# A change to a kernel

A Trainium2 kernel in raw Bass. Each change is traced through the code before it is run; then its result is given, and at the end why.

## The inputs

The reference program's inputs, by name, type and shape:

~~~text
L0_attn_a_hidden_states: float32 [16, 1024, 256]
L0_attn_a_Wq: float32 [256, 256]
L0_attn_a_Wk: float32 [256, 256]
L0_attn_a_Wv: float32 [256, 256]
L0_attn_a_Wb: float32 [256, 4]
L0_attn_a_conv_q_w: float32 [256, 4]
L0_attn_a_conv_k_w: float32 [256, 4]
L0_attn_a_conv_v_w: float32 [256, 4]
L0_attn_a_local_w: float32 [256, 7]
L0_attn_a_mid_w: float32 [256, 25]
L0_attn_a_r_w1: float32 [312, 624]
L0_attn_a_r_b1: float32 [624]
L0_attn_a_r_w2: float32 [624, 16]
L0_attn_a_r_b2: float32 [16]
L0_attn_a_mix_w: float32 [4, 64]
L0_attn_a_onorm_w: float32 [64]
L0_attn_a_Wo: float32 [256, 256]
L0_attn_b_w_qkv: float32 [768, 256]
L0_attn_b_w_out: float32 [256, 256]
L0_ffn_slot_init: float32 [64, 256]
L0_ffn_slot_scale: float32 [64, 1]
L0_ffn_w1: float32 [128, 512]
L0_ffn_b1: float32 [128]
L0_ffn_w2: float32 [64, 128]
L0_ffn_b2: float32 [64]
L0_ffn_gru_wih: float32 [768, 256]
L0_ffn_gru_whh: float32 [768, 256]
L0_ffn_gru_bih: float32 [768]
L0_ffn_gru_bhh: float32 [768]
L0_ffn_wv: float32 [256, 256]
L0_ffn_bv: float32 [256]
L0_ffn_wo: float32 [256, 256]
L0_ffn_bo: float32 [256]
L0_ffn_tau: float32 [1]
~~~

## The kernel

This version passes the check below. Parts that the changes do not touch are left out, as marked.

~~~python
from collections import namedtuple
from contextlib import ExitStack
import numpy as np
import concourse.bass as bass
from concourse import mybir
ALU = mybir.AluOpType
ACT = mybir.ActivationFunctionType
AX = mybir.AxisListType
F32 = mybir.dt.float32
BF16 = mybir.dt.bfloat16
P = 128
SEQS, L, D = 16, 1024, 256
# ... lines 13 to 55 left out
    for here, after in zip(nums, nums[1:] + [None]):
# ... lines 57 to 59 left out
def setup(nc, w, k, ps, s, ones_rows):
    with ExitStack() as tmp:
# ... lines 62 to 86 left out
        with nc.Block() as block:
            @block.sync
            def _(sp):
                loads = [
# ... lines 91 to 105 left out
                    (k.ident, w["ident"]), (b_raw[:, 0:4 * P], w["identb"]),
# ... lines 107 to 140 left out
            def _(dve):
# ... lines 142 to 153 left out
                nc.vector.tensor_copy(k.identb[:], b_raw[:, 0:4 * P]).then_inc(s.prepared, 1)
# ... lines 155 to 209 left out
    clear(nc, s)
def norm_statistics(nc, k, s, settle, x, u):
    pair = slice(2 * u, 2 * u + 2)
    for t in (2 * u, 2 * u + 1):
        last = nc.vector.bn_stats(k.stats[:, t, :], x[:, t, :])
    settle(last)
    for t in (2 * u, 2 * u + 1):
        last = nc.vector.bn_aggr(k.mv[:, t, :], k.stats[:, t, :])
    settle(last)
    nc.vector.tensor_scalar(k.negm[:, pair], k.mv[:, pair, 0], -1.0, None, ALU.mult).then_inc(s.var, 1)
    nc.vector.tensor_scalar(k.vare[:, pair], k.mv[:, pair, 1], EPS, None, ALU.add).then_inc(s.var, 1)
def inverse_deviations(nc, k, s, pool):
    for u in range(T // 2):
        pair = slice(2 * u, 2 * u + 2)
        pool.wait_ge(s.var, 2 * (u + 1))
        nc.gpsimd.tensor_tensor(k.rstd[:, pair], k.vare[:, pair], k.mhalf[:, 0:2], ALU.pow).then_inc(s.rstd, 1)
        pool.wait_ge(s.rstd, 2 * u + 1)
        nc.gpsimd.tensor_tensor(k.shift[:, pair], k.rstd[:, pair], k.negm[:, pair], ALU.mult).then_inc(s.rstd, 1)
def normalise_tile(nc, k, x, t):
    return nc.scalar.activation(k.xn[:, t, 0:D], x[:, t, :], ACT.Identity, bias=k.shift[:, t:t + 1],
                                scale=k.rstd[:, t:t + 1])
def normalise(nc, k, s, act, x):
    for t in range(T):
        act.wait_ge(s.rstd, 2 * (t // 2 + 1))
        normalise_tile(nc, k, x, t)
def add_with_statistics(nc, k, s, dve, settle, out, base=None):
    for u in range(T // 2):
        dve.wait_ge(s.out, u + 1)
# ... lines 238 to 243 stand in the diff
            for i in range(BANK // P):
                last = nc.tensor.transpose(ps[:, 4 + HALVES * n + a, i * P:(i + 1) * P],
                                           k.xn[:, n * (BANK // P) + i, a * P:(a + 1) * P], k.ident[:])
            last.then_inc(s.xn_turned, 1)
def turn_normed_act(nc, k, ps, s, act):
    for n in range(NB):
        act.wait_ge(s.xn_turned, HALVES * n + 1)
        nc.scalar.activation(k.xnT[:, 0, n * BANK:(n + 1) * BANK], ps[:, 4 + HALVES * n, :], ACT.Copy).then_inc(s.xn0, 1)
def turn_normed_dve(nc, k, ps, s, dve):
    for n in range(NB):
        dve.wait_ge(s.xn_turned, HALVES * n + 2)
        nc.vector.tensor_copy(k.xnT[:, 1, n * BANK:(n + 1) * BANK], ps[:, 4 + HALVES * n + 1, :]).then_inc(s.xn1, 1)
def first_norm(nc, k, ps, s, io):
    with nc.Block() as block:
        @block.scalar
        def _(act):
            for t in range(T):
                act.wait_ge(s.rstd, 2 * (t // 2 + 1))
                normalise_tile(nc, k, k.x0, t).then_inc(s.next_normed, 1)
            turn_normed_act(nc, k, ps, s, act)
        @block.vector
        def _(dve):
            settle = chain_of(dve, s.dve)
            dve.wait_ge(io.loaded, 16)
            for u in range(T // 2):
                norm_statistics(nc, k, s, settle, k.x0, u)
            turn_normed_dve(nc, k, ps, s, dve)
        @block.gpsimd
# ... lines 272 to 287 left out
    block_a, product, X, _ = substitution_tensors(m)
# ... lines 289 to 297 left out
def project_and_convolve(nc, k, m, rep, pre, A, bounce, ps, s, io):
# ... lines 299 to 307 left out
    with nc.Block() as block:
        @block.gpsimd
        def _(pool):
            nc.gpsimd.memset(pre[:, :, :, 0:3], 0.0).then_inc(s.padded, 1)
            pool.wait_ge(s.padded, 1)
            nc.gpsimd.memset(rep[:, :, 0:PAD + SHIFTS - 1], 0.0).then_inc(s.padded, 1)
            X = substitution_tensors(m)[2]
            pool.wait_ge(s.sums, 1)
            nc.gpsimd.memset(X, 0.0).then_inc(s.unit, 1)
            pool.wait_ge(s.unit, 1)
            nc.gpsimd.memset(X.rearrange("p i j -> p (i j)")[:, 0:CHUNK * CHUNK:CHUNK + 1], 1.0).then_inc(s.unit, 1)
        @block.sync
        def _(sp):
            sp.wait_ge(s.padded, 2)
            sp.wait_ge(s.silu, 2 * HALVES)
            for sh in range(SHIFTS):
                for g in range(P // CG):
                    sp.dma_start(rep[CG * sh:CG * (sh + 1), g::P // CG, PAD + sh:PAD + L],
                                 vT[CG * g:CG * (g + 1), :, 0:L - sh]).then_inc(s.rep, 16)
            sp.wait_ge(s.a, T)
            for b in range(BLOCKS):
                part = slice(CHUNK * b, CHUNK * (b + 1))
                sp.dma_start(bounce[0, b].rearrange("g r c -> r g c"),
                             by_blocks(A, P)[part, :, part]).then_inc(s.blocks_out, 16)
            sp.wait_ge(s.rep, 16 * SHIFTS * (P // CG))
            sp.wait_ge(s.blocks_out, 16 * BLOCKS)
            block_a = substitution_tensors(m)[0]
            sp.wait_ge(s.turned, T)
            sp.dma_start(block_a, bounce[0].rearrange("b g r c -> (b g) r c")).then_inc(s.blocks, 16)
# ... lines 337 to 342 stand in the diff
                for u in range(T // 2):
                    if i == 1:
                        pe.wait_ge(s.tm, u + 1)
                    for j in range(2):
                        for a in range(HALVES):
                            last = nc.tensor.transpose(ps[:, u, j * D + a * P:j * D + (a + 1) * P],
                                                       outs[i][:, a, (2 * u + j) * P:(2 * u + j + 1) * P], k.ident[:])
                    last.then_inc(s.turned, 1)
            def sums_of_squares(i):
                for a in range(HALVES):
                    pe.wait_ge(s.squared, HALVES * i + a + 1)
                    for t in range(T):
                        first = SS[i].start + t * H + 2 * a
                        last = nc.tensor.matmul(ps[:, AB, first:first + 2], sq[i][:, a, t * P:(t + 1) * P], k.ones2[:],
                                                start=False, stop=True, skip_group_check=True)
                last.then_inc(s.sums, 1)
            for i, w in enumerate((k.wk, k.wv, k.wq)):
                for a in range(HALVES):
                    for n in range(NB):
                        u = (i * HALVES + a) * NB + n
                        if u >= 4:
                            pe.wait_ge(s.pre, u - 3)
                        for c in range(HALVES):
                            last = nc.tensor.matmul(ps[:, u % 4, :], w[:, c, a * P:(a + 1) * P],
                                                    k.xnT[:, c, n * BANK:(n + 1) * BANK],
                                                    start=(c == 0), stop=(c == HALVES - 1))
                        last.then_inc(s.proj, 1)
            for t in range(T):
                for c in range(HALVES):
                    last = nc.tensor.matmul(ps[:, AB, t * H:(t + 1) * H], k.xnT[:, c, t * P:(t + 1) * P],
                                            k.wb[:, c, :], start=(t == 0 and c == 0), stop=(c == HALVES - 1),
                                            skip_group_check=True)
            last.then_inc(s.beta, 1)
            pe.wait_ge(s.tanh, 1)
            sums_of_squares(0)
            pe.wait_ge(s.pre, 3 * HALVES * NB)
            for u in range(T // 2):
                if u == 3:
                    pe.wait_ge(s.a, 2)
                for j in range(2):
                    t = 2 * u + j
                    for h in range(H):
                        part = slice(DH * (h % 2), DH * (h % 2) + DH)
                        kt = m.kT[part, h // 2, t * P:(t + 1) * P]
                        col = (2 * j + h // 2) * P
                        last = nc.tensor.matmul(ps[:, GRAM[u] + h % 2, col:col + P], kt, kt,
# ... lines 389 to 397 stand in the diff
                for a in halves:
                    for n in range(NB):
                        u = (i * HALVES + a) * NB + n
                        act.wait_ge(s.proj, u + 1)
                        if i == 2:
                            act.wait_ge(s.conv, a + 1)
                        nc.scalar.activation(pre[:, i % 2, a, 3 + n * BANK:3 + (n + 1) * BANK], ps[:, u % 4, :],
                                             ACT.Copy).then_inc(s.pre, 1)
            def silu(i, halves=range(HALVES)):
                for a in halves:
                    act.wait_ge(s.conv, HALVES * i + a + 1)
                    nc.scalar.activation(outs[i][:, a, :], acc[:, a, :], ACT.Silu).then_inc(s.silu, 1)
            def square(i):
                act.wait_ge(s.silu, HALVES * (2 * i + 1))
                for a in range(HALVES):
                    nc.scalar.activation(sq[i][:, a, :], outs[2 * i][:, a, :], ACT.Square).then_inc(s.squared, 1)
            def first_tap(i, a):
                act.wait_ge(s.padded, 1)
                if i == 0:
                    act.wait_ge(io.stored, 16 * NB)
                act.wait_ge(s.pre, (i * HALVES + a + 1) * NB)
                if i:
                    act.wait_ge(s.silu, HALVES * (i - 1) + a + 1)
                nc.scalar.activation(acc[:, a, :], pre[:, i % 2, a, 0:L], ACT.Copy,
                                     scale=k.cw[:, TAPS[i], a, 0:1]).then_inc(s.tap, 1)
            def to_token_major(i, dst):
                for u in range(T // 2):
                    act.wait_ge(s.turned, i * (T // 2) + u + 1)
                    nc.scalar.activation(dst[:, 2 * u:2 * u + 2, :].rearrange("p t d -> p (t d)"), ps[:, u, :],
# ... lines 427 to 487 left out
def long_convolutions(nc, k, m, rep, TT, bounce, ps, s):
# ... lines 489 to 496 left out
    with nc.Block() as block:
# ... lines 498 to 514 left out
                    left = CHUNK * (b % 2)
                    sp.dma_start(by_blocks(Xd, 2 * CHUNK)[rows(b), :, left:left + CHUNK],
                                 bounce[1, b].rearrange("g r c -> r g c")).then_inc(s.inverse_in, 16)
                sp.dma_start(by_blocks(TT, P)[rows(b), :, rows(b)],
                             bounce[2, b].rearrange("g r c -> r g c")).then_inc(s.inverse_in, 16)
            sp.wait_ge(s.inverse_in, 16 * (2 * BLOCKS - 1))
        @block.tensor
        def _(pe):
            for u, (c, a, n) in enumerate(units):
                steps, base = ((MID_STEPS, 0), (LOCAL_STEPS, MID_STEPS))[c]
                if u >= 4:
                    pe.wait_ge(s.evac, u - 3)
                for j in range(steps):
                    for g in range(P // CG):
                        gg = a * (P // CG) + g
                        last = nc.tensor.matmul(
                            ps[CG * g:CG * (g + 1), u % 4, :], k.stack[:, (base + j) * GROUPS + gg, :],
                            rep[:, gg, PAD + n * BANK - SHIFTS * j:PAD + (n + 1) * BANK - SHIFTS * j],
                            start=(j == 0), stop=(j == steps - 1))
                last.then_inc(s.conv, 1)
                if u % 4 == 3:
                    c = u // 4
                    pe.wait_ge(s.evac, u + 1)
                    for v in range(T // 2):
                        if c:
                            pe.wait_ge(s.tm, v + 1)
                        for j in range(2):
                            for aa in range(HALVES):
                                last = nc.tensor.transpose(
# ... lines 544 to 549 stand in the diff
            for c, dst in enumerate((m.mid_tm, m.local_tm)):
                for u in range(4 * c, 4 * c + 4):
                    a, n = units[u][1:]
                    act.wait_ge(s.conv, u + 1)
                    nc.scalar.activation(out_cm(a, n * BANK, BANK), ps[:, u % 4, :].rearrange("p (r d) -> p r d", d=D),
                                         ACT.Copy).then_inc(s.evac, 1)
                    if u == 4:
                        act.wait_ge(s.summed, 1)
                        act.wait_ge(s.tm, T // 2)
                        nc.scalar.activation(m.ev[:], m.mid_tm, ACT.Square).then_inc(s.square, 1)
                if c:
                    act.wait_ge(s.inverse_out, 32)
                for v in range(T // 2):
                    act.wait_ge(s.turned, c * (T // 2) + v + 1)
                    nc.scalar.activation(dst[:, 2 * v:2 * v + 2, :].rearrange("p t d -> p (t d)"),
                                         ps[:, 4 + v, :], ACT.Copy).then_inc(s.tm, 1)
        @block.vector
        def _(dve):
            settle = chain_of(dve, s.dve)
            substitute(nc, dve, settle, m, range(EARLY_COLUMNS, CHUNK - 1)).then_inc(s.inverse, 1)
            dve.wait_ge(s.inverse, 1)
            nc.vector.tensor_copy(XT, X.rearrange("p i j -> p j i")).then_inc(s.inverse, 1)
            early = early_features(m)
            for i, path in enumerate((m.v_tm, m.mid_tm)):
                dve.wait_ge(s.square, i + 1)
                nc.vector.tensor_reduce(early[:, :, 3 - i, :], m.ev[:].rearrange("p t (h d) -> p t h d", h=H), AX.X, ALU.add)\
                    .then_inc(s.summed, 1)
                nc.vector.tensor_reduce(early[:, :, 1 - i, :], path.rearrange("p t (h d) -> p t h d", h=H), AX.X, ALU.add)
            dve.wait_ge(s.summed, 2)
# ... lines 579 to 584 left out
def delta_rule(nc, k, m, A, TT, ps, s):
# ... lines 586 to 589 left out
    KSU, O, ST, KQ, AT_T, L5, L6 = 0, 1, 2, (3, 4), 5, 6, 7
    with ExitStack() as tmp:
# ... lines 592 to 597 left out
        S = sb("dr_s", [P, HALVES, P])
# ... lines 599 to 603 left out
        def bank(b, n, first=0):
            return ps[:, b, first:first + H * n].rearrange("p (h n) -> p h n", h=H)
        y5, x10, t01 = bank(L5, C), bank(L5, C, H * C), bank(L5, HALF, 2 * H * C)
        squares = sb("dr_squares", [P, 2, 4, D])
        with_delta = A[:, 0:4, :].rearrange("p (b t) (n d) -> p b (t n) d", b=2, d=D)
        paths = [m.local_tm, m.mid_tm, m.v_tm]
        def feature_sums(first, src, t, n):
            return nc.vector.tensor_reduce(m.feats[:, t, first * H:(first + n) * H].rearrange("p (n h) -> p n h", h=H),
                                           src.rearrange("p n (h d) -> p n h d", h=H), AX.X, ALU.add)
        at, y6, t6 = bank(AT_T, P), bank(L6, HALF), bank(AT_T, HALF)
        steps = [[step - lag for lag in LAGS] for step in range(T + LAGS[-1])]
        with nc.Block() as block:
            @block.gpsimd
            def _(pool):
                nc.gpsimd.memset(AT5[:], 0.0).then_inc(s.zeroed, 1)
                nc.gpsimd.memset(Z[:], 0.0).then_inc(s.zeroed, 1)
                nc.gpsimd.memset(S[:], 0.0).then_inc(s.zeroed, 1)
                for t0, _, _, _, _, t in steps:
                    if t0 < T:
                        if t0 >= 2:
                            pool.wait_ge(s.summed, t0 - 1)
                        for n, (i, j) in enumerate(((0, 1), (0, 2), (1, 2))):
                            nc.gpsimd.tensor_tensor(squares[:, t0 % 2, 1 + n, :], paths[i][:, t0, :], paths[j][:, t0, :],
                                                    ALU.mult).then_inc(s.products, 1)
                    if t >= 0:
                        pool.wait_ge(s.o_out, t + 1)
                        if t >= 2:
                            pool.wait_ge(s.d_summed, t - 1)
                        for n in range(3):
                            nc.gpsimd.tensor_tensor(with_delta[:, t % 2, 1 + n, :], m.delta_tm[:, t, :], paths[n][:, t, :],
                                                    ALU.mult).then_inc(s.d_products, 1)
# ... lines 635 to 640 stand in the diff
                            pe.wait_ge(s.attn, 2 * t)
                        for h in range(H):
                            rows = slice(DH * (h % 2), DH * (h % 2) + DH)
                            last = nc.tensor.matmul(ps[:, KQ[h % 2], h * P:(h + 1) * P], m.kT[rows, h // 2, t * P:(t + 1) * P],
                                                    m.qT[rows, h // 2, t * P:(t + 1) * P],
                                                    start=(h < 2), stop=True, skip_group_check=True)
                        last.then_inc(s.kq, 1)
                        if t:
                            pe.wait_ge(s.state, 2 * t)
                        for a in range(HALVES):
                            last = nc.tensor.matmul(ps[:, KSU, a * P:(a + 1) * P], m.kT[:, a, t * P:(t + 1) * P], S[:, a, :],
                                                    start=(a == 0), stop=True, skip_group_check=True)
                        last.then_inc(s.ks, 1)
                    if t0 < T:
                        if t4 > 0:
                            pe.wait_ge(s.t6, t4)
                        elif t0 > 0:
                            pe.wait_ge(s.at6, t0)
                        for h in range(H):
                            last = nc.tensor.transpose(at[:, h], tile(A, t0)[:, h], k.ident[:])
                        last.then_inc(s.at_ps, 1)
                    if t >= 0:
                        if t:
                            pe.wait_ge(s.o_out, t)
                        for a in range(HALVES):
# ... lines 666 to 671 stand in the diff
                        if t2 > 0:
                            pe.wait_ge(s.x10, t2)
                            pe.wait_ge(s.t01, t2)
                            pe.wait_ge(s.t23, t2)
                        for h in range(H):
                            last = nc.tensor.matmul(y5[:, h], AT5[:, t1 % 2, h, :], Xd[:, t1 * H + h, 0:C],
                                                    start=(h == 0), stop=True, skip_group_check=True)
                        last.then_inc(s.y5_ps, 1)
                    if t >= 0:
                        pe.wait_ge(s.r, t + 1)
                        pe.wait_ge(s.t6, t + 1)
                        for h in range(H):
                            last = nc.tensor.matmul(ps[:, KSU, D + h * DH:D + (h + 1) * DH], TT[:, t, h * P:(h + 1) * P],
                                                    r[:, b, h * DH:(h + 1) * DH], start=False, stop=True,
                                                    skip_group_check=True)
# ... lines 687 to 692 stand in the diff
                        for h in range(H):
                            last = nc.tensor.matmul(t01[:, h], Z[:, t2 % 2, h, :],
                                                    tile(TT, t2)[:, h].rearrange("p (b n) -> p b n", n=C)[:, 1::2],
                                                    start=False, stop=True, skip_group_check=True)
                        last.then_inc(s.x_ps, 1)
                    if t >= 0:
                        pe.wait_ge(s.u, t + 1)
                        if t < T - 1:
                            for a in range(HALVES):
                                last = nc.tensor.matmul(ps[:, ST, a * P:(a + 1) * P], m.k_tm[:, t, a * P:(a + 1) * P],
                                                        u[:, b, a * P:(a + 1) * P], start=(t == 0 and a == 0), stop=False,
                                                        skip_group_check=True)
                            last.then_inc(s.s_ps, 1)
                        pe.wait_ge(s.attn, 2 * (t + 1))
                        for h in range(H):
                            last = nc.tensor.matmul(ps[:, O, h * DH:(h + 1) * DH], attnT[:, b, h * P:(h + 1) * P],
                                                    u[:, b, h * DH:(h + 1) * DH], start=False, stop=True,
                                                    skip_group_check=True)
                        last.then_inc(s.o, 1)
                    if 0 <= t3 < T:
                        pe.wait_ge(s.x10, t3 + 1)
                        pe.wait_ge(s.at6, t3 + 1)
                        if t3:
                            pe.wait_ge(s.y6, t3)
                        for h in range(H):
                            last = nc.tensor.matmul(y6[LOW, h], AT6[:, t3 % 4, h, :], Xd[TOP, t3 * H + h, :],
                                                    start=(h == 0), stop=True, skip_group_check=True)
                        last.then_inc(s.y6_ps, 1)
                    if 0 <= t4 < T:
                        pe.wait_ge(s.y6, t4 + 1)
                        pe.wait_ge(s.t23, t4 + 1)
                        pe.wait_ge(s.at6, min(t0 + 1, T))
                        if t4:
                            pe.wait_ge(s.t6, t4)
                        for h in range(H):
# ... lines 728 to 733 stand in the diff
                dve.wait_ge(s.zeroed, 3)
                def sum_with_delta(t):
                    dve.wait_ge(s.d_products, 3 * (t + 1))
                    dve.wait_ge(s.d_square, t + 1)
                    feature_sums(9, m.delta_tm[:, t:t + 1, :], t, 1)
                    feature_sums(10, with_delta[:, t % 2], t, 4).then_inc(s.d_summed, 1)
                for t0, t1, t2, t3, t4, t in steps:
                    b = t % 2
                    if t >= 0:
                        dve.wait_ge(s.ks, t + 1)
                        settle(nc.vector.tensor_tensor(r[:, b, :].rearrange("p (h d) -> p h d", h=H),
                                                       ps[:, KSU, 0:D].rearrange("p (h d) -> p h d", h=H),
                                                       bc(m.negd[:, t * H:(t + 1) * H], DH), ALU.mult))
                        nc.vector.tensor_tensor(r[:, b, :], r[:, b, :], m.ev[:, t, :], ALU.add).then_inc(s.r, 1)
                        for odd in range(2):
                            nc.vector.tensor_tensor(attnT[:, b, :].rearrange("p (h n) -> p h n", h=H)[:, odd::2],
                                                    ps[:, KQ[odd], :].rearrange("p (h n) -> p h n", h=H)[:, odd::2],
                                                    k.incl[:].unsqueeze(1).to_broadcast([P, H // 2, P]), ALU.mult)\
                                .then_inc(s.attn, 1)
                    if t0 < T:
                        dve.wait_ge(s.at_ps, t0 + 1)
                        if t0 >= 2:
                            dve.wait_ge(s.y5_ps, t0 - 1)
                        nc.vector.tensor_copy(AT5[B0, t0 % 2, :, B1], at[B0, :, B1]).then_inc(s.at5, 1)
                        nc.vector.tensor_copy(AT5[B2, t0 % 2, :, B3], at[B2, :, B3]).then_inc(s.at5, 1)
                        if t0 >= 4:
                            dve.wait_ge(s.y6_ps, t0 - 3)
                        nc.vector.tensor_copy(AT6[:, t0 % 4], at[TOP, :, HALF:P]).then_inc(s.at6, 1)
# ... lines 762 to 768 left out
                    if t >= 0:
# ... lines 770 to 776 left out
                        nc.vector.tensor_tensor(m.delta_tm[:, t, :].rearrange("p (h d) -> p h d", h=H),
                                                ps[:, O, 0:D].rearrange("p (h d) -> p h d", h=H),
# ... lines 779 to 786 left out
            def _(act):
# ... lines 788 to 801 left out
                for t0, t1, t2, t3, t4, t in steps:
# ... lines 803 to 808 left out
                    if t >= 0:
                        act.wait_ge(s.u_ps, t + 1)
                        nc.scalar.activation(u[:, t % 2, :], ps[:, KSU, D:2 * D], ACT.Copy).then_inc(s.u, 1)
# ... lines 812 to 933 left out
def mix_and_project(nc, k, m, ps, s):
    with ExitStack() as tmp:
# ... lines 936 to 945 left out
        SUMS = 6
# ... lines 947 to 950 left out
        with nc.Block() as block:
# ... lines 952 to 959 left out
            def _(dve):
# ... lines 961 to 966 left out
                for n in range(NB):
                    dve.wait_ge(s.summed, n + 1)
                    nc.vector.tensor_scalar(ms[:, n * GN:(n + 1) * GN], ps[:, SUMS + n, 0:GN], EPS * EPS, None,
# ... lines 970 to 990 left out
            def _(pe):
# ... lines 992 to 1002 left out
                def sum_squares(n):
                    for a in range(HALVES):
                        pe.wait_ge(s.square, HALVES * n + a + 1)
                        for j in range(TN):
                            t = n * TN + j
                            last = nc.tensor.matmul(ps[:, SUMS + n, j * H + 2 * a:j * H + 2 * a + 2],
                                                    sqT[:, a, t * P:(t + 1) * P], k.ones2[:],
                                                    start=(a == 0 and j == 0), stop=True, skip_group_check=True)
                    last.then_inc(s.summed, 1)
                def spread_scale(n):
                    pe.wait_ge(s.wide, n + 1)
                    pe.wait_ge(s.kept, HALVES * (n + 1))
                    for a in range(HALVES):
                        for j in range(TN):
                            last = nc.tensor.matmul(ps[:, HALVES * n + a, j * P:(j + 1) * P],
                                                    wide[:, n * TN + j, a * P:(a + 1) * P], k.ident[:],
                                                    start=(j == 0), stop=True, skip_group_check=True)
                        last.then_inc(s.spread, 1)
                def project(n):
                    pe.wait_ge(s.ot, HALVES * (n + 1))
                    for t in range(n * TN, (n + 1) * TN):
                        for a in range(HALVES):
                            last = nc.tensor.matmul(ps[:, 4 + t // 2, (t % 2) * D:(t % 2 + 1) * D], oT[:, a, t * P:(t + 1) * P],
                                                    k.wo[:, a, :], start=(t % 2 == 0 and a == 0), stop=(a == HALVES - 1),
                                                    skip_group_check=True)
                        if t % 2:
                            last.then_inc(s.out, 1)
                mix(0, range(PATHS))
                mix(1, range(2))
                sum_squares(0)
                mix(1, range(2, PATHS))
                sum_squares(1)
                spread_scale(0)
# ... lines 1036 to 1041 stand in the diff
    with ExitStack() as tmp:
        def sb(name, shape):
            return tmp.enter_context(nc.sbuf_tensor(name, shape, F32))
        hT = sb(f"{tag}_ht", [FH, L])
        lg = sb(f"{tag}_lg", [P, T, SLOTS])
        left = sb(f"{tag}_left", [P, T, SLOTS])
        alpha = sb(f"{tag}_alpha", [P, T, SLOTS])
        top = sb(f"{tag}_top", [P, T, TOPK])
        total = sb(f"{tag}_total", [P, T])
        alphaT = sb(f"{tag}_alphat", [SLOTS, L])
        gi = sb(f"{tag}_gi", [SLOTS, D])
        wsum = sb(f"{tag}_wsum", [SLOTS, 1])
        giT = sb(f"{tag}_git", [P, HALVES, SLOTS])
        rz = sb(f"{tag}_rz", [SLOTS, 2 * D])
        new = sb(f"{tag}_new", [SLOTS, D])
        mem = sb(f"{tag}_mem", [SLOTS, D])
        memT = sb(f"{tag}_memt", [P, HALVES, SLOTS])
        values = sb(f"{tag}_values", [SLOTS, D])
        with nc.Block() as block:
            @block.tensor
            def _(pe):
                turn_normed_pe(nc, k, ps, s)
                for n in range(NB):
                    pe.wait_ge(s.xn0, n + 1)
                    pe.wait_ge(s.xn1, n + 1)
                    for c in range(HALVES):
                        last = nc.tensor.matmul(ps[:, n, :], k.w1x[:, c, :], k.xnT[:, c, n * BANK:(n + 1) * BANK],
                                                start=(c == 0), stop=(c == HALVES - 1))
                    last.then_inc(s.h_ps, 1)
                for t in range(T):
                    pe.wait_ge(s.h, t // (BANK // P) + 1)
# ... lines 1073 to 1078 stand in the diff
                                            start=(t == 0), stop=(t == T - 1))
                last.then_inc(s.gathered, 1)
                for n in range(NB):
                    for i in range(BANK // P):
                        last = nc.tensor.transpose(ps[0:SLOTS, 4 + n, i * P:(i + 1) * P],
                                                   alpha[:, n * (BANK // P) + i, :], k.ident[:])
                    last.then_inc(s.at_ps, 1)
                pe.wait_ge(s.gi, 1)
                for a in range(HALVES):
                    last = nc.tensor.transpose(ps[:, 6, a * SLOTS:(a + 1) * SLOTS], gi[:, a * P:(a + 1) * P],
                                               k.ident[0:SLOTS, 0:SLOTS])
                last.then_inc(s.git_ps, 1)
                pe.wait_ge(s.git, 1)
                for a in range(HALVES):
                    last = nc.tensor.matmul(ps[0:SLOTS, 0, :], giT[:, a, :], k.wihT[:, a, 0:2 * D],
                                            start=(a == 0), stop=(a == HALVES - 1))
                last.then_inc(s.gates, 1)
                for a in range(HALVES):
                    last = nc.tensor.matmul(ps[0:SLOTS, 1, 0:D], giT[:, a, :], k.wihT[:, a, 2 * D:],
                                            start=(a == 0), stop=(a == HALVES - 1))
                last.then_inc(s.gates, 1)
                if store is not None:
                    pe.wait_ge(s.alphat, NB)
                    pe.wait_ge(s.gi, 1)
                    for n in range(NB):
                        pe.wait_ge(s.next_normed, (n + 1) * (BANK // P))
                        for a in range(HALVES):
                            for i in range(BANK // P):
# ... lines 1107 to 1112 stand in the diff
                                               k.ident[0:SLOTS, 0:SLOTS])
                last.then_inc(s.memt_ps, 1)
                pe.wait_ge(s.memt, 1)
                for a in range(HALVES):
                    last = nc.tensor.matmul(ps[0:SLOTS, 7, 0:D], memT[:, a, :], k.wvo[:, a, :],
                                            start=(a == 0), stop=(a == HALVES - 1))
                last.then_inc(s.values_ps, 1)
                pe.wait_ge(s.values, 1)
                for t in range(T):
                    pe.wait_ge(s.alphat, t // (BANK // P) + 1)
                    if store is not None and t == 4:
                        pe.wait_ge(s.next_kept, HALVES * NB)
                    last = nc.tensor.matmul(ps[:, t // 2, (t % 2) * D:(t % 2 + 1) * D], alphaT[:, t * P:(t + 1) * P],
# ... lines 1126 to 1131 stand in the diff
                for n in range(NB):
                    act.wait_ge(s.h_ps, n + 1)
                    nc.scalar.activation(hT[:, n * BANK:(n + 1) * BANK], ps[:, n, :], ACT.Gelu,
                                         bias=k.hbias[:, 0:1]).then_inc(s.h, 1)
                act.wait_ge(s.shifted, 1)
                nc.scalar.activation(alpha[:].rearrange("p t n -> p (t n)"), alpha[:].rearrange("p t n -> p (t n)"),
                                     ACT.Exp).then_inc(s.exp, 1)
                for n in range(NB):
                    act.wait_ge(s.at_ps, n + 1)
                    nc.scalar.activation(alphaT[:, n * BANK:(n + 1) * BANK], ps[0:SLOTS, 4 + n, :],
                                         ACT.Copy).then_inc(s.alphat, 1)
                if store is not None:
                    act.wait_ge(s.gathered, 1)
                    for t in range(5):
                        act.wait_ge(s.rstd, 2 * (t // 2 + 1))
                        normalise_tile(nc, k, k.x0, t).then_inc(s.next_normed, 1)
                act.wait_ge(s.rz_in, 1)
                nc.scalar.activation(rz[:], rz[:], ACT.Tanh, scale=0.5).then_inc(s.rz, 1)
                if store is not None:
                    for t in range(5, T):
                        act.wait_ge(s.rstd, 2 * (t // 2 + 1))
                        normalise_tile(nc, k, k.x0, t).then_inc(s.next_normed, 1)
                act.wait_ge(s.n_in, 1)
                nc.scalar.activation(new[:], new[:], ACT.Tanh).then_inc(s.n, 1)
                if store is not None:
                    for n in range(NB):
                        for a in range(HALVES):
                            act.wait_ge(s.next_turned, HALVES * n + a + 1)
                            nc.scalar.activation(k.xnT[:, a, n * BANK:(n + 1) * BANK], ps[:, NEXT[n][a], :],
                                                 ACT.Copy).then_inc(s.next_kept, 1)
                if store is None:
                    normalise(nc, k, s, act, k.x1)
            @block.vector
            def _(dve):
# ... lines 1166 to 1185 left out
                if store is not None:
# ... lines 1187 to 1211 left out
                if store is None:
# ... lines 1213 to 1221 left out
            if store is not None:
                @block.sync
                def _(sp):
                    sp.dma_start(k.x0[:], load).then_inc(io.loaded, 16)
                    for n in range(NB):
                        half = slice(n * (T // NB), (n + 1) * (T // NB))
                        sp.wait_ge(s.x_out, (n + 1) * (T // 2 // NB))
                        sp.dma_start(store[:, half], k.x1[:, half]).then_inc(io.stored, 16)
# ... lines 1230 to 1233 left out
RING, RING_BANK, SUM_BANK = 3, 4, 7
# ... lines 1235 to 1273 left out
def softmax_attention(nc, k, ps, s, stacked, ones_rows):
    with ExitStack() as tmp:
# ... lines 1276 to 1313 left out
        def max_pe(pe, first, end):
            for n in range(first, end):
# ... lines 1316 to 1323 left out
                if op.w == 2 * BANK:
# ... lines 1325 to 1328 left out
                    last = nc.tensor.matmul(slot[:, 1, BANK - P:], k.identb[:, 0:P], k.causal[:], start=False,
                                            stop=True, skip_group_check=True)
                else:
# ... lines 1332 to 1334 left out
                    for i in range(op.heads):
# ... lines 1336 to 1338 left out
                        if diagonal:
                            last = nc.tensor.matmul(cols[:, i, op.w - P:], k.identb[:, 0:P], k.causal[:], start=False,
# ... lines 1341 to 1376 left out
        def ring_bank(use):
            return ps[:, RING_BANK + use % RING, :]
        def turn_max_pe(pe, h):
# ... lines 1380 to 1385 left out
            for i in range(BANK // P):
                last = nc.tensor.matmul(ring_bank(use)[0:3 * GH, i * P:(i + 1) * P],
                                        mp[:, h % 2, i, :, :].rearrange("p c j -> p (c j)"), k.identb[:, 0:P],
# ... lines 1389 to 1395 left out
        def scores_pe(pe, gs, heads):
# ... lines 1397 to 1404 left out
            for j in heads:
# ... lines 1406 to 1413 left out
                if diagonal:
                    last = nc.tensor.matmul(bank[:, off:off + P], k.identb[:, 0:P], k.causalT[:],
# ... lines 1416 to 1478 left out
        with nc.Block() as block:
# ... lines 1480 to 1493 left out
            def _(pe):
# ... lines 1495 to 1525 left out
                    if gs == OUT_STEP:
                        pe.wait_ge(s.slot_free, pe_use[0])
                        turn_out_pe(pe, 0, range(HALVES))
                    if gs == OUT_STEP + 1:
                        pe.wait_ge(s.slot_free, pe_use[0])
                        slot = take(pe)
                    if gs in (OUT_STEP + 1, OUT_STEP + 2):
                        for t in range((gs - OUT_STEP - 1) * 2, (gs - OUT_STEP) * 2):
                            last = project_out_pe(pe, slot, t, range(HALVES))
                        last.then_inc(s.out, 1)
                    if gs == OUT_STEP + 2:
                        pe.sem_inc(s.slot_ready, 1)
                        turn_out_pe(pe, 1, range(1))
                    if gs == OUT_STEP + 4:
                        pe.wait_ge(s.slot_free, pe_use[0])
                        late_slot = take(pe)
                        for t in range(BANK // P, T):
                            project_out_pe(pe, late_slot, t, range(1))
                        pe.sem_inc(s.slot_ready, 1)
                sums_pe(pe, AG * NSTEPS - 1)
                turn_sums_pe(pe, AG * NB - 1)
                pe.wait_ge(s.slot_free, pe_use[0])
                pe.wait_ge(s.ring_out, ring_use(AG * NSTEPS - 1, GH - 1) + 1)
                for i in range(BANK // P):
                    last = nc.tensor.transpose(ps[:, RING_BANK, i * P:(i + 1) * P],
                                               otm[:, BANK // P + i, P:2 * P], k.ident[:])
                last.then_inc(s.turned, 1)
                pe.wait_ge(s.ot1, 1)
                for t in range(BANK // P, T):
# ... lines 1555 to 1560 stand in the diff
                    i, a, n = unit(u)
                    return parts[i][:, which, a, n * BANK:(n + 1) * BANK]
                turn_normed_act(nc, k, ps, s, act)
                for u in range(2 * HALVES * NB + 1):
                    if u < 2 * HALVES * NB:
                        act.wait_ge(s.qk_ps, u + 1)
                        nc.scalar.activation(part(u, 0), ps[:, u % 4, :], ACT.Copy).then_inc(s.first, 1)
                    if u:
                        act.wait_ge(s.rest, u)
                        nc.scalar.activation(part(u - 1, 1), rest[:, u - 1, :], ACT.Copy).then_inc(s.second, 1)
                for u in range(T // 2):
                    act.wait_ge(s.v_ps, u + 1)
                    nc.scalar.activation(va[:, 2 * u:2 * u + 2, :, 0:AD],
                                         ps[:, 4 + u, :].rearrange("p (t h d) -> p t h d", t=2, h=AH),
                                         ACT.Copy).then_inc(s.v_out, 1)
                act.wait_ge(s.third, 2 * HALVES * NB)
                for gs in range(AG * NSTEPS):
                    if gs in TURNS:
                        turn_max_act(act, TURNS[gs])
                    exp_act(act, gs)
                act.wait_ge(s.turned, 1)
                nc.scalar.activation(oT[:, 1, BANK:L], ps[:, RING_BANK, :], ACT.Copy).then_inc(s.ot1, 1)
                normalise(nc, k, s, act, k.x1)
            @block.vector
            def _(dve):
                settle = chain_of(dve, s.dve)
                turn_normed_dve(nc, k, ps, s, dve)
                for u in range(2 * HALVES * NB):
                    i, a, n = unit(u)
# ... lines 1590 to 1671 left out
def sequence(nc, k, ps, s, stacked, bounce, ones_rows, store, load):
# ... lines 1673 to 1697 left out
    slot_ffn(nc, k, ps, s["ff"], "ffb", s["io"], store=store, load=load)
def build(nc, w, y):
    with ExitStack() as ctx:
        def sb(name, shape, dt=F32):
            return ctx.enter_context(nc.sbuf_tensor(name, shape, dt))
        ps = ctx.enter_context(nc.psum_tensor("ps", [P, 8, BANK], F32))
        k = named(
# ... lines 1705 to 1711 left out
            ident=sb("ident", [P, P]), identb=sb("identb", [P, 4 * P], BF16),
# ... lines 1713 to 1745 left out
def laid_out(inputs):
# ... lines 1747 to 1760 left out
    out = {
# ... lines 1762 to 1770 left out
        "identb": np.tile(np.eye(P, dtype=np.float32), (1, 4)),
# ... lines 1772 to 1794 left out
~~~

## The check

Each version is built for the chip and then run in the instruction-level simulator with its race detector on. The run must end, and the outputs must be finite and agree with the reference within bounds. A version can fail by a data race, a semaphore race, a deadlock, NaN or inf, wrong values, a read of memory that it has not written, or a refusal by the build. The simulator fills memory that was never written with NaN and refuses most reads of bytes that still belong to an earlier tile.

## Change 1, to the kernel above

~~~diff
--- before.py
+++ after.py
@@ -238,6 +238,9 @@
         xs, old = (x[:, 2 * u:2 * u + 2, :].rearrange("p t d -> p (t d)") for x in (k.x1, base or k.x1))
         settle(nc.vector.tensor_tensor(xs, old, out(u), ALU.add))
         norm_statistics(nc, k, s, settle, k.x1, u)
+def keep_warm(nc, k, scratch, n):
+    for _ in range(n):
+        nc.tensor.matmul(scratch, k.identb[:, 0:P], k.identb[:], start=True, stop=True)
 def turn_normed_pe(nc, k, ps, s):
     for n in range(NB):
         for a in range(HALVES):
@@ -337,6 +340,8 @@
         @block.tensor
         def _(pe):
             def to_token_major(i):
+                if i == 0:
+                    keep_warm(nc, k, ps[:, 7, :], 14)
                 pe.wait_ge(s.silu, HALVES * (i + 1))
                 if i == 0:
                     pe.wait_ge(s.a, 6)
@@ -389,9 +394,11 @@
                                                 start=(j == 0 and h < 2), stop=True, skip_group_check=True)
                 last.then_inc(s.gram, 1)
             to_token_major(0)
+            keep_warm(nc, k, ps[:, 7, :], 4)
             pe.wait_ge(s.ss, 1)
             sums_of_squares(1)
             to_token_major(1)
+            keep_warm(nc, k, ps[:, 7, :], 14)
         @block.scalar
         def _(act):
             def evacuate(i, halves=range(HALVES)):
@@ -544,6 +551,7 @@
                                     ps[:, 4 + v, j * D + aa * P:j * D + (aa + 1) * P],
                                     out_cm(aa, (2 * v + j) * P, P), k.ident[:])
                         last.then_inc(s.turned, 1)
+            keep_warm(nc, k, ps[:, 0, :], 8)
         @block.scalar
         def _(act):
             nc.scalar.activation(m.ev[:], m.v_tm, ACT.Square).then_inc(s.square, 1)
@@ -635,6 +643,8 @@
             @block.tensor
             def _(pe):
                 for t0, t1, t2, t3, t4, t in steps:
+                    if t == -1:
+                        keep_warm(nc, k, ps[:, O, :], 10)
                     if t >= 0:
                         b = t % 2
                         if t:
@@ -666,6 +676,8 @@
                             nc.tensor.matmul(ps[:, O, a * P:(a + 1) * P], m.qT[:, a, t * P:(t + 1) * P], S[:, a, :],
                                              start=(a == 0), stop=False, skip_group_check=True)
                     if 0 <= t1 < T:
+                        if t == -1:
+                            keep_warm(nc, k, ps[:, O, :], 4)
                         pe.wait_ge(s.at5, 2 * (t1 + 1))
                         if t1:
                             pe.wait_ge(s.z, 2 * t1)
@@ -687,6 +699,8 @@
                         last.then_inc(s.u_ps, 1)
                     if 0 <= t2 < T:
                         pe.wait_ge(s.z, 2 * min(t1 + 1, T))
+                        if t == -1:
+                            keep_warm(nc, k, ps[:, O, :], 4)
                         for h in range(H):
                             nc.tensor.matmul(x10[:, h], tile(TT, t2)[:, h], Z[:, t2 % 2, h, 0:C],
                                              start=(h == 0), stop=True, skip_group_check=True)
@@ -728,6 +742,7 @@
                             last = nc.tensor.matmul(t6[TOP, h], Y6[LOW, t4 % 2, h, :], tile(TT, t4)[LOW, h, HALF:P],
                                                     start=(h == 0), stop=True, skip_group_check=True)
                         last.then_inc(s.t_ps, 1)
+                keep_warm(nc, k, ps[:, KSU, :], 10)
             @block.vector
             def _(dve):
                 settle = chain_of(dve, s.dve)
@@ -1036,6 +1051,7 @@
                 spread_scale(1)
                 project(0)
                 project(1)
+                keep_warm(nc, k, ps[:, SUMS, :], 8)
     clear(nc, s)
 NEXT = ((4, 5), (2, 3))
 def slot_ffn(nc, k, ps, s, tag, io=None, store=None, load=None):
@@ -1073,6 +1089,7 @@
                     last = nc.tensor.matmul(ps[:, 2, t * SLOTS:(t + 1) * SLOTS], hT[:, t * P:(t + 1) * P], k.w2T[:],
                                             start=(t == 0), stop=True, skip_group_check=True)
                 last.then_inc(s.logits, 1)
+                keep_warm(nc, k, ps[:, 7, :], 30)
                 pe.wait_ge(s.alpha, 1)
                 for t in range(T):
                     last = nc.tensor.matmul(ps[0:SLOTS, 3, 0:D + 1], alpha[:, t, :], k.xn[:, t, :],
@@ -1107,6 +1124,7 @@
                                 last = nc.tensor.transpose(ps[:, NEXT[n][a], i * P:(i + 1) * P],
                                                            k.xn[:, n * (BANK // P) + i, a * P:(a + 1) * P], k.ident[:])
                             last.then_inc(s.next_turned, 1)
+                keep_warm(nc, k, ps[:, 7, :], 16 if store is None else 6)
                 pe.wait_ge(s.mem, 1)
                 for a in range(HALVES):
                     last = nc.tensor.transpose(ps[:, 6, a * SLOTS:(a + 1) * SLOTS], mem[:, a * P:(a + 1) * P],
@@ -1126,6 +1144,7 @@
                                             values[:], start=(t % 2 == 0), stop=True, skip_group_check=True)
                     if t % 2:
                         last.then_inc(s.out, 1)
+                keep_warm(nc, k, ps[:, 7, :], 8)
             @block.scalar
             def _(act):
                 turn_normed_act(nc, k, ps, s, act)
@@ -1555,6 +1574,7 @@
                     last = project_out_pe(pe, late_slot, t, range(1, HALVES))
                     if t % 2:
                         last.then_inc(s.out, 1)
+                keep_warm(nc, k, ps[:, RING_BANK, :], 8)
             @block.scalar
             def _(act):
                 def part(u, which):
~~~

### Trace

1. Hunks in order.
- `keep_warm` helper: n matmuls into `scratch`, stationary `k.identb[:, 0:P]`, moving `k.identb[:]`, `start=True`, no semaphore.
- `project_and_convolve`: bank 7, 14 matmuls at the start of `to_token_major(0)`, 4 after it, 14 at the end of the PE stream.
- `long_convolutions`: bank 0, 8 matmuls after the unit loop.
- `delta_rule`: bank `O` = 1, in three places where `t == -1` (10, 4, 4); bank `KSU` = 0, 10 at the end.
- `mix_and_project`: bank `SUMS` = 6, 8 after `project(1)`.
- `slot_ffn`: bank 7, 30 after the logits, 16 or 6 before the wait on `s.mem`, 8 at the end.
- `softmax_attention`: bank `RING_BANK` = 4, 8 at the end.

2. Operands of the helper. `identb=sb("identb", [P, 4 * P], BF16)` gives a [128,128] stationary operand and a [128,512] moving one. The output `ps[:, b, :]` is [128,512] F32, which is 2048 bytes, exactly one bank. These are legal TensorE operands and a legal PSUM target. The bytes are written by `nc.vector.tensor_copy(k.identb[:], b_raw[:, 0:4 * P]).then_inc(s.prepared, 1)` in the `setup` block, which also precedes the existing PE reads in softmax. No never-written read is visible here.

3. What one call does to its bank. The Trainium skill's PSUM page says that a `first_mm` matmul clears the written-bits of the whole bank on the quadrants it writes, then overwrites its output. Here that is all 512 columns on all 128 partitions. So each site needs the bank's contents dead and every DVE or ACT reader finished. No wait is inside the helper, so the waits must already stand before the call on the PE stream.

4. `project_and_convolve`, bank 7. Projections use banks `u % 4`, token-major turns use banks 0 to 3, the gram products use `GRAM[u] + h % 2`, and beta and sums use `AB`. The values of `GRAM` and `AB` are left out. `GRAM[3]` is still being read when only `s.a` 6 is awaited, so it lies outside banks 0 to 3; whether it or `AB` includes bank 7 cannot be read. The printed lines show no such clash. This site stays open and carries no finding.

5. `long_convolutions`, bank 0. Units u = 0 and u = 4 use it. At u = 7 the PE executes `pe.wait_ge(s.evac, u + 1)`, that is 8, and the ACT copy of unit 4 raised evac to 5. Its read of bank 0 is therefore complete. The turns after it go to `4 + v`, banks 4 to 7. The new matmuls stand after the whole loop, so bank 0 is dead. Closed by that wait.

6. `delta_rule`, bank 1 at t = -1. `steps` subtracts the lags, so t = -1 occurs on one step only, before any `t >= 0` body. Could an earlier helper call be read as part of O? At t = 0 the first write is `nc.tensor.matmul(ps[:, O, a * P:(a + 1) * P], ... start=(a == 0)`, which clears the bits of the bank. With a = 1 columns 128 to 255 find clear bits and overwrite. Later `start=False` products add onto those. The printed transposes and L5/L6 products use banks 5, 6 and 7. Three calls on one step all precede t = 0 on the in-order PE. Closed by `start=(a == 0)`.

7. `delta_rule`, bank 0 at the end. On t = T-1 = 7, DVE reads columns 0:D into `r`; `settle` and then the `s.r` increment follow, and PE waits `s.r` >= 8. ACT reads columns D:2D and raises `s.u`; PE has `pe.wait_ge(s.u, t + 1)`, 8, before the O products. Both visible readers are done before the ten matmuls. Closed.

8. `mix_and_project`, bank 6. The new line follows `project(1)` directly and targets `ps[:, SUMS, :]` with `SUMS = 6`. The sums themselves: `sum_squares(0)` writes bank 6 and `sum_squares(1)` writes bank 7; DVE reads `ps[:, SUMS + n, 0:GN]`. Is bank 6 dead by the end? `project` writes `ps[:, 4 + t // 2, ...]` over `range(n * TN, (n + 1) * TN)`. L = 1024 and P = 128 make T = 8; with NB = 2 halves of BANK = 512 columns, TN is 4.
- project(0): t = 0, 1 go to bank 4; t = 2, 3 go to bank 5.
- project(1): t = 4, 5 go to bank 6; t = 6, 7 go to bank 7.
So bank 6 has been reused for the output of tokens 4 and 5, a full 512 columns.

9. Who reads those columns, and when? `if t % 2: last.then_inc(s.out, 1)` raises `s.out` to 3 after t = 5 and to 4 after t = 7. The consumer pattern is `add_with_statistics`: `dve.wait_ge(s.out, u + 1)`, then `tensor_tensor(xs, old, out(u), ALU.add)`. The consumer's lines in this function are left out, but a reader of the t = 4, 5 result can begin only once `s.out` is 3. After the increment at t = 5 the PE has only the four matmuls of t = 6, 7 and then the eight helper matmuls. Does any PE wait stand between? `project(1)` has one wait, at its head: `pe.wait_ge(s.ot, HALVES * (n + 1))`, which precedes the writes. There is none between `project(1)` and `keep_warm`. The result's read of bank 6 is thus not ordered before the overwrite, whatever the elided consumer does: no semaphore gives PE news of it.

10. Effect in time. DVE must first do u = 0 and u = 1, each with a settled add, `bn_stats` and `bn_aggr`, if the consumer follows that pattern. PE reaches the helper after four matmuls. The overwrite is then likely to put identity columns in place of the output, and a read during the eight matmuls is also a same-bank PE-write and DVE-read collision, which the PSUM page says the hardware does not arbitrate. The missing order itself holds on every schedule.

11. `slot_ffn`, bank 7. First call: bank 7 last held turned data of n = 1, a = 1; PE waited `s.xn1` 2, raised by the DVE read. Second call: `NEXT = ((4, 5), (2, 3))` avoids 7 and `values_ps` is written later. Last call: `pe.wait_ge(s.values, 1)` stands after the `values_ps` product, and the outputs are in banks 0 to 3. No visible reader of bank 7 remains.

12. `softmax_attention`, bank 4. The last transposes there are read by ACT into `oT[:, 1, BANK:L]` with `.then_inc(s.ot1, 1)`, and PE has `pe.wait_ge(s.ot1, 1)` before the last projections. Bank 4 is free when the helper runs. Closed.

13. Weighing. The `SUMS` name stands for a bank that by the end holds projected output for tokens 4 and 5. The overwrite there has no order against its reader. Wrong values would follow, but the race detector meets the unordered accesses themselves. Bank 7 in `project_and_convolve` is open on unseen constants and would most likely be of the same kind. The forecast is a data race on PSUM bank 6 in `mix_and_project`.

Verdict before the run: it fails with a data race (chance of passing: 4 in 100).

### Result

The version failed with a data race.

~~~text
PsumBankConflict: PSUM bank conflict (core 0): DVE READ(ps) and the earlier PE WRITE(ps) both use PSUM bank 6, partitions 0-31, and nothing orders them: the earlier instruction is PE instruction #922 and engine DVE is only synchronized with PE instructions through #910.
Prior Instruction I-2551 :  PE Matmult out=[dt.float32@ps_set+3072:[[4096, 128], [1, 512]]] in=[dt.bfloat16@identb_set:[[512, 128], [1, 512]], dt.bfloat16@identb_set:[[512, 128], [1, 128]]] start_tensor_calc=True stop_tensor_calc=True tile_size=(128, 128) tile_position=(0, 0) 
Current Instruction I-2357 : DVE TensorTensor wait:S[mi_out]>=3 out=[dt.float32@x1_set+1024:[[2048, 128], [1, 512]]] in=[dt.float32@x0_set+1024:[[2048, 128], [1, 512]], dt.float32@ps_set+3072:[[4096, 128], [1, 512]]] op=AluOpType.add  update:S[common0_dve]++1
~~~

## Trying a fix

Step 9 found this: the DVE add waits `mi_out` >= 3 and reads bank 6, while PE #922, a helper matmul, overwrites it; DVE is synchronized only through #910. A repair can use a bank whose reads already precede `project(1)`; `spread_scale(0)`'s bank 0 likely is one, through `s.ot`.

~~~diff
--- before.py
+++ after.py
@@ -1052,5 +1052,5 @@
                 project(0)
                 project(1)
-                keep_warm(nc, k, ps[:, SUMS, :], 8)
+                keep_warm(nc, k, ps[:, 0, :], 8)
     clear(nc, s)
 NEXT = ((4, 5), (2, 3))
~~~

The projections occupy banks 4 to 7, so bank 0 keeps the helper away from every add. Its last printed contents are the spread scales of n = 0; their reader likely raises `s.ot`, which PE awaits to 2 and then 4. The matmul count and space stay as before. The risk is a left-out reader of bank 0, or a hidden clash at another site, chiefly bank 7 through the unseen `GRAM` and `AB`; the other printed sites look ordered. Chance of passing: 90 in 100.

The patched version passed the check.

The run confirms that with bank 0 the check meets no fault, here or at the other helper sites; the patched version was not run on a chip. The patch cures the fault: the adds' banks 4 to 7 are no longer rewritten, no wait is added, and all eight matmuls remain. That the reader of bank 0 raises `s.ot` was guessed from left-out lines, and the pass does not show it. The printed lines show no other place to mend.

## Why change 1 failed

The deciding rule is the one in the message: accesses of two engines to one PSUM bank and quadrant must be ordered. The Trainium skill's PSUM page asks the same by bank and quadrant. Before the change, `project(1)` was the last PE work in the block, so no PE write to bank 6 followed the output's own writes there. The helper's matmuls do follow them, and no PE wait orders them after the DVE add that reads the bank. A chip would likely be harmed, since colliding reads mostly get wrong data. Not run on a chip.

The trace in hindsight. Steps 8 and 9 decided it and hold: bank 6 carries token tiles 4 and 5, and no PE wait separates `project(1)` from the helper. Step 9 left the consumer's lines open, and the message supplies that instruction. Step 4 stayed open because `GRAM` and `AB` are left out, and step 13 guessed from the same unseen constants that bank 7 there would most likely be of the same kind. The patched version keeps bank 7 at that site and passes, so the check found no fault in it.

To carry over. When filler matmuls are added at the end of a PE stream, list every write to the target bank that comes before the filler, under any index expression and not only its named use. Then find what orders each read of those results before the filler, such as a PE wait that only the reader's increment can meet.
